# A change to a kernel

A Trainium2 kernel in raw Bass. Each change is traced through the code before it is run; then its result is given, and at the end why.

## The inputs

The reference program's inputs, by name, type and shape:

~~~text
L0_attn_x: float32 [4, 1024, 512]
L0_attn_norm1_w: float32 [512]
L0_attn_wq: float32 [512, 256]
L0_attn_wk: float32 [512, 256]
L0_attn_wv: float32 [512, 512]
L0_attn_w_ig: float32 [512, 8]
L0_attn_b_ig: float32 [8]
L0_attn_w_fg: float32 [512, 8]
L0_attn_b_fg: float32 [8]
L0_attn_w_og: float32 [512, 512]
L0_attn_mh_w: float32 [512]
L0_attn_w_out: float32 [512, 512]
L0_attn_norm2_w: float32 [512]
L0_attn_w_gate: float32 [512, 2048]
L0_attn_w_up: float32 [512, 2048]
L0_attn_w_down: float32 [2048, 512]
L0_ffn_lut: float32 [16]
L0_ffn_gate_idx: int32 [1376, 512]
L0_ffn_up_idx: int32 [1376, 512]
L0_ffn_down_idx: int32 [512, 1376]
~~~

## The kernel

This version passes the check below. Parts that the changes do not touch are left out, as marked.

~~~python
import concourse.bass as bass
from concourse import mybir
from contextlib import ExitStack
import numpy as np
P = 128
D = 512
KT = D // P
H = 8
DQ = 32
DV = 64
VS = DV + 1
G = 2
HG = H // G
BATCH, SEQ = 4, 1024
TOK = 512
NB = TOK // P
HALVES = SEQ // TOK
# ... lines 18 to 24 left out
UNITS = NB * G
# ... lines 26 to 78 left out
class Steps:
    def __init__(self, sem, per_pass, names, credit=0, ahead=0):
        self.sem, self.per_pass, self.names, self.credit, self.ahead = sem, per_pass, names, credit, ahead
    def of(self, at, k, name):
        n = len(self.names)
        step = self.names.index(name) + 1
        b, half = at
        const = (half * self.per_pass) * n + step + self.credit + self.ahead * n
        if isinstance(k, int):
            const, k = const + k * n, None
        value = b * (HALVES * self.per_pass * n) + const
        return value if k is None else value + k * n
    def before(self, at):
        return self.of(at, 0, self.names[0]) - 1
class FirstAhead(Steps):
    def __init__(self, sem, per_pass, names, early, credit=0):
        Steps.__init__(self, sem, per_pass, names, credit)
# ... lines 96 to 103 left out
class Tiles:
    def __init__(self, sems, per_pass, done):
        self.gate = Steps(sems["pe_gate"], per_pass, ["done"], credit=done)
        self.up = Steps(sems["pe_up"], per_pass, ["done"], credit=2 + done)
        self.down = Steps(sems["pe_down"], per_pass, ["done"], credit=2 + done)
        self.tanh = Steps(sems["act_tanh"], per_pass, ["done"], credit=done)
        self.hid = Steps(sems["act_hid"], per_pass, ["hi"], credit=done)
        self.gated = Steps(sems["vec_gate"], per_pass, ["done"], credit=1 + done)
        self.hm = Steps(sems["vec_hm"], per_pass, ["done"], credit=1 + done)
        self.low = Steps(sems["pool_hid"], per_pass, ["lo"], credit=1 + done)
def program(nc, x, w_attn, w_gates, norm1, b_gates, mh_w, norm2, w_mlp, lut, idx, out):
# ... lines 115 to 117 left out
    with ctx:
        def sb(name, shape, dt=f32):
            return ctx.enter_context(nc.sbuf_tensor(name, shape, dt))
        def sem(name):
            return ctx.enter_context(nc.semaphore(name))
        mlp_parts = nc.dram_tensor("mlp_parts", (NM, P, 6 * D), f32, kind="Internal").ap()
# ... lines 124 to 129 stand in the diff
        with nc.sbuf_tensor("look_w", [P, 16, D], f32) as look_w:
            pass
        with nc.sbuf_tensor("raw_mlp", [P, 4, 4 * D], f32) as raw_mlp:
            pass
        WVO = [sb(f"vo_w_{s}", [P, 2, KT, D], f32r) for s in ("hi", "lo")]
        WO = [sb(f"out_w_{s}", [P, KT, D], f32r) for s in ("hi", "lo")]
        WG = sb("gates_w", [P, KT, 2, 2 * H], f32r)
        with nc.sbuf_tensor("va_second", [P, NB * H * VS], f32) as va_second:
# ... lines 138 to 140 left out
        with nc.sbuf_tensor("first_rows", [P, 12, D], f32) as first_rows:
            pass
        W3 = sb("gud", [P, 2, 3, 2, D], f32r)
        XN = [sb(f"xn_{i}", [P, NB, D]) for i in range(2)]
        XH = [[sb(f"act{i}_{s}", [P, KT, TOK], f32r) for s in ("hi", "lo")] for i in range(2)]
        th = sb("th", [P, TOK])
        hm = sb("hm", [P, TOK])
# ... lines 148 to 154 stand in the diff
        ar = sb("ar", [P, HG, P])
        ex = sb("ex", [P, HG, P])
        ct = sb("ct", [P, HG, P])
        vw = sb("vw", [P, 2, HG, VS])
        tt = sb("tt", [P, HG, VS])
        hr = sb("hr", [P, H, VS])
        hn = sb("hn", [P, H, DV])
        kv = sb("kv", [P, G, HG, VS])
        kvc = sb("kvc", [P, G, VS])
        MX = sb("MX", [P, H, P], f32r)
        AL = sb("AL", [P, TOK], f32r)
        mhl = sb("mhl", [P, TOK])
# ... lines 167 to 202 left out
        def ah(at):
            flat = (hr if here(at, SECOND) else hn)[0:H, :, :].rearrange("p a b -> p (a b)")
            return flat[:, 0:TOK].bitcast(f32r)
        def qn(at, i):
            if here(at, SECOND):
                return th[:, i % 2 * H * DQ:(i % 2 + 1) * H * DQ]
            return vw[:, :, :, :].rearrange("p a b c -> p (a b c)")[:, i % 2 * H * DQ:(i % 2 + 1) * H * DQ]
        def va_(at):
# ... lines 211 to 218 stand in the diff
        ix = raw_gu[:, 0, :].rearrange("p (a n) -> p a n", a=2).bitcast(i32)
        yz = raw_gu[:, 1, :].rearrange("p (a n) -> p a n", a=2)
        xn_first = first_rows[:, 0:NB, :]
        ar2, ex2, ct2, qbd2 = [first_rows[:, NB + i, :].rearrange("p (h n) -> p h n", h=HG) for i in range(4)]
# ... lines 223 to 229 left out
        ACC = [ctx.enter_context(nc.psum_tensor(f"acc{i}", [P, D], f32)) for i in range(NB)]
        GB = ctx.enter_context(nc.psum_tensor("gate_bank", [P, TOK], f32))
        UB = ctx.enter_context(nc.psum_tensor("up_bank", [P, TOK], f32))
        A = ctx.enter_context(nc.psum_tensor("bank_a", [P, TOK], f32))
        B = ctx.enter_context(nc.psum_tensor("bank_b", [P, TOK], f32))
        AB = [B, A]
# ... lines 236 to 252 left out
        ld_wg = sem("ld_wg")
        ld_wr = [sem(f"ld_wr{i}") for i in range(2)]
# ... lines 255 to 260 stand in the diff
        look_b0 = sem("look_b0")
        look_act = sem("look_act")
# ... lines 263 to 282 left out
        pe_unit = FirstAhead(sem("pe_unit"), UNITS, ["exponents", "scores", "values", "state"], 2, credit=1)
        pe_hoT = Steps(sem("pe_hoT"), NB, ["done"])
        pe_out = Steps(sem("pe_out"), NB, ["done"])
        pe_h2T = Steps(sem("pe_h2T"), NB, ["done"])
# ... lines 287 to 293 stand in the diff
        act_hoT = Steps(sem("act_hoT"), NB, ["hi"])
        act_h2T = Steps(sem("act_h2T"), NB, ["hi"])
        act_xT = Steps(sem("act_xT"), NB, ["hi"], ahead=NB)
        ROWS = ["natural", "summed", "scaled", "biased", "m0", "g0", "cum", "a", "a_hi", "a_lo", "max", "m_hi", "m_lo",
# ... lines 298 to 303 stand in the diff
        vec_x1 = Steps(sem("vec_x1"), NB, ["x1", "stats", "mv", "ms", "ms2"])
        vec_h2 = Steps(sem("vec_h2"), NB, ["done"])
        vec_h2S = Steps(sem("vec_h2S"), NB, ["scaled"])
        vec_h2T = Steps(sem("vec_h2T"), NB, ["lo"], credit=1)
# ... lines 308 to 310 left out
        vec_xT = Steps(sem("vec_xT"), NB, ["lo"], ahead=NB)
        vec_out = Steps(sem("vec_out"), NB, ["done"], credit=1)
        pool_mx = Steps(sem("pool_mx"), NB, ["done"], credit=1)
        act_qbd = Steps(sem("act_qbd"), UNITS, ["h0", "h1", "h2", "h3"])
        pool_vw = Steps(sem("pool_vw"), UNITS, ["done"])
# ... lines 316 to 318 left out
        vec_rest = Steps(sem("vec_rest"), 2 * NB, ["done"], credit=1 - BATCH * HALVES * 2 * NB)
# ... lines 320 to 329 left out
        MLP = Tiles(tile_sems, NM, 0)
        GHO = Tiles(tile_sems, NF, BATCH * HALVES * (NM - NF))
        POOL_CONSTS = 14
        IDENT_DONE = 3
        FIRST, SECOND, TAIL = (0, 0), (0, 1), (BATCH, 0)
        def here(at, place):
            return isinstance(at[0], int) and at == place
        def previous(at):
            return at[0], at[1] - 1
# ... lines 339 to 376 left out
        def pick(at, u, even, odd):
            return odd if here(at, FIRST) and u % 2 else even
        def xt_bank(at, i):
            return ACC[2 + i % 2] if here(at, FIRST) else (B, A, GB, UB)[i]
        def ho_bank(at, i):
# ... lines 382 to 387 stand in the diff
            return WQ[s] if kind == 0 else WVO[s][:, kind - 1, :, :] if kind < 3 else WO[s]
        def loads(of, at, t):
# ... lines 390 to 392 left out
            done = BATCH * HALVES * (NM - NF) // 2
# ... lines 394 to 397 left out
        def tiles_left(e, steps, at):
            if not here(at, FIRST):
                e.wait_ge(steps.sem, steps.before(previous(at)))
        def wait(e, steps, at, k, name="done"):
            e.wait_ge(steps.sem, steps.of(at, k, name))
        block = ctx.enter_context(nc.Block())
        @block.sync
        def _(sp):
# ... lines 406 to 413 left out
            for dst, src in ((n1[:], norm1), (lt[:], lut), (n2[:], norm2), (gb[:], b_gates)):
                sp.dma_start(dst, src).then_inc(ld_const, 16)
            sp.dma_start(raw_dn[:, 0:KT * 2 * H], w_gates).then_inc(ld_wg, 16)
            def load_w(kind):
                for z in range(2):
                    dst = XN[1][:, 2 * z:2 * z + 2, :].rearrange("p k n -> p (k n)") if kind == 1 else raw_gu[:, z, :]
                    sp.dma_start(dst, w_attn[2 * kind + z]).then_inc((ld_wv if kind == 1 else ld_wr)[z], 16)
# ... lines 421 to 428 left out
            def load_mlp(m):
                dst = raw_part(m).rearrange("p g n -> p (g n)")
                sp.dma_start(dst, w_mlp[m]).then_inc(ld_mlp[m % 4], 16)
# ... lines 432 to 441 left out
            def load_gu(of, at, t):
                z = slot(of, at, t)
                sp.wait_ge(of.up.sem, of.up.of(at, t, "done") - 2)
                src = (mlp_parts if of is MLP else ghost_parts)[t, :, 0:4 * D]
                sp.dma_start(W3[:, z, 0:2, :, :].rearrange("p g z n -> p (g z n)").bitcast(f32), src).then_inc(ld_gu[z], 16)
            def load_dn(of, at, t):
                z = slot(of, at, t)
                sp.wait_ge(of.down.sem, of.down.of(at, t, "done") - 2)
                src = (mlp_parts if of is MLP else ghost_parts)[t, :, 4 * D:6 * D]
                sp.dma_start(W3[:, z, 2, :, :].rearrange("p z n -> p (z n)").bitcast(f32), src).then_inc(ld_dn[z], 16)
# ... lines 452 to 462 left out
            def store_xt(n, parts):
                for s in range(2):
                    src = parts[s][:, :, :].rearrange("p k n -> p (k n)").bitcast(f32)
                    if isinstance(n, int):
                        dst = xt_parts[n, s]
                    else:
                        dst = xt_parts[bass.ds(n, 1), s].rearrange("a p n -> (a p) n")
                    sp.dma_start(dst, src).then_inc(st_xt, 16)
# ... lines 471 to 476 stand in the diff
            sp.dma_start(xn_first, rows_of(x, TOK)).then_inc(ld_x[1], 16)
# ... lines 478 to 482 left out
            load_w(3)
# ... lines 484 to 489 stand in the diff
            wait(sp, pe_v, SECOND, NB - 1)
# ... lines 491 to 497 left out
            def tiles(at):
                b, half = at
                mb = previous(at)
# ... lines 501 to 506 stand in the diff
                            store_dn(t - 1)
                        if 1 <= t and t + 3 < NM:
                            load_mlp(t + 3)
                    elif t + 1 < NM:
                        load_gu(MLP, mb, t + 1)
                    elif here(at, TAIL):
# ... lines 513 to 518 left out
                    if t == 0 and not here(at, SECOND):
                        wait(sp, vec_out, previous(mb), NB - 1)
                        sp.sem_inc(sp_passed, 1)
                        first = (b * HALVES + half) * TOK + -2 * TOK
                        sp.dma_start(rows_of(mlp_rows, first), XN[1 - half][:]).then_inc(st_mlp[1 - half], 16)
                        if not here(at, TAIL):
                            pair_stored(sp, at, span_of(kind)[0] - 1)
                            sp.sem_inc(sp_passed, 1)
                            reload_vo(2)
# ... lines 528 to 533 stand in the diff
                            reload_vo(1)
                        upto = uppers_by(kind, t) if t == NM - 1 else uppers_by(kind, t - 1) if t else 0
# ... lines 536 to 538 left out
                    if here(at, TAIL):
# ... lines 540 to 544 left out
                    if t == 11:
                        wait(sp, vec_x1, at, NB - 1, "x1")
                        sp.sem_inc(sp_passed, 1)
                        sp.dma_start(rows_of(x1_rows, (b * HALVES + half) * TOK), XN[half][:]).then_inc(st_x1, 16)
# ... lines 549 to 566 left out
            sp.wait_ge(ld_vo[0], 32 + 32 * HALVES * (BATCH - 1))
            sp.wait_ge(ld_vo[1], 32 * HALVES * (BATCH - 1))
            sp.wait_ge(st_xt, 32 * (BATCH * HALVES - 1))
            sp.wait_ge(st_x1, 16 * BATCH * HALVES)
            blocks = [(BATCH + n // HALVES, n % HALVES) for n in range(BATCH * HALVES)]
            for n, at in enumerate(blocks):
                half = at[1]
                for t in range(NF):
# ... lines 575 to 587 left out
                    if t == 3:
                        if n:
                            wait(sp, vec_out, blocks[n - 1], NB - 1)
                            sp.dma_start(rows_of(out, (n - 1) * TOK), rest[1 - half]).then_inc(st_out[1 - half], 16)
# ... lines 592 to 597 left out
                    if t == 5:
                        sp.wait_ge(vec_rest.sem, vec_rest.before(at))
                        sp.dma_start(rest[2], rows_of(x1_rows, n * TOK)).then_inc(ld_rest[1], 16)
                    if t == 6:
# ... lines 602 to 604 left out
                        sp.dma_start(rest[3], rows_of(mlp_rows, n * TOK)).then_inc(ld_rest[2], 16)
# ... lines 606 to 613 left out
        def _(pe):
            pe.sem_inc(pe_unit.sem, 1)
            pe.sem_inc(MLP.up.sem, 2)
            pe.sem_inc(MLP.down.sem, 2)
            def split(dst, lhs, rhs, first=True, last=True):
                for k, (l, r) in enumerate(zip(lhs, rhs)):
                    for n, (a, c) in enumerate(((0, 0), (0, 1), (1, 0))):
                        mm = pe.matmul(dst, l[a], r[c], start=first and k == 0 and n == 0,
# ... lines 622 to 626 left out
            def toks(i):
                return slice(i * P, (i + 1) * P)
            def proj(at, n, begin=0, end=3 * KT):
# ... lines 630 to 639 left out
                elif n < 2:
                    wait(pe, vec_xT, previous(at), NB - 2 + n, "lo")
# ... lines 642 to 647 left out
                for c in range(begin, end):
                    k, (a, w) = c // 3, ((0, 0), (0, 1), (1, 0))[c % 3]
                    mm = pe.matmul(pj_bank(at, n)[:], XH[at[1]][a][:, k, toks(i)], w_part(w, kind)[:, k, :],
                                   start=c == 0, stop=c == 3 * KT - 1)
                if end == 3 * KT:
                    mm.then_inc((pe_qk, pe_v, pe_o)[kind].sem, 1)
            def transposes(dst, srcs, stage):
                for k, s in enumerate(srcs):
                    mm = pe.transpose(dst[:, k * P:(k + 1) * P], s, ident[:])
                mm.then_inc(stage.sem, 1)
# ... lines 658 to 664 stand in the diff
                           + [kn_(at)[:, i, g * P:(g + 1) * P] for g in range(G)], pe_qkT)
            def unit_1(at, u):
                j, g = u // G, u % G
# ... lines 668 to 672 left out
                elif here(at, FIRST):
                    if u >= 2:
                        wait(pe, vec_unit, at, u - 2, "heads")
                elif u >= 4 and u % 2 == 1 or u == 3:
                    wait(pe, vec_hoT, at, u // 2 - 1, "lo")
                else:
# ... lines 679 to 699 stand in the diff
                mm.then_inc(pe_unit.sem, 1)
            def unit_3(at, u):
                j, g = u // G, u % G
                wait(pe, vec_unit, at, u, "before")
                wait(pe, pool_vw, at, u)
                for h in range(HG):
                    mm = pe.matmul(pick(at, u, B, ACC[1])[h * DQ:(h + 1) * DQ, 0:VS], kn_(at)[:, j, g * P + h * DQ:g * P + (h + 1) * DQ],
                                   vw[:, u % 2, h, :], start=True, stop=True, tile_position=(0, h * DQ))
                mm.then_inc(pe_unit.sem, 1)
            def ho_T(at, i):
                wait(pe, vec_norm, at, i, "gated")
                if not here(at, FIRST):
                    wait(pe, vec_unit, at, min(2 * i + 2, UNITS - 1), "heads")
                elif i == 0:
                    wait(pe, vec_rows, SECOND, 0, "summed")
# ... lines 715 to 721 stand in the diff
                wait(pe, vec_hoT, at, NB - 1, "lo")
                if here(at, FIRST):
                    if i == 0:
                        wait(pe, vec_unit, at, UNITS - 1, "update")
                        wait(pe, act_v, SECOND, NB - 1)
                        pe.wait_ge(pool_w, 2)
                elif i == 0:
                    wait(pe, vec_unit, at, UNITS - 1, "update")
                elif i >= 2:
                    wait(pe, vec_x1, at, i - 2, "x1")
                split((ACC[i] if here(at, FIRST) else AB[i % 2])[:], [pair(XH[at[1]], S_, k, toks(i)) for k in range(KT)],
# ... lines 733 to 743 left out
            def x_T(at, i, src):
# ... lines 745 to 747 left out
                elif here(at, FIRST):
                    if i >= 2:
                        wait(pe, vec_xT, at, i - 2, "lo")
                elif i < 2:
                    wait(pe, vec_h2S, at, i + 2, "scaled")
                else:
                    wait(pe, MLP.gated if i == 2 else MLP.hm, previous(at), NM - 1)
                transposes(xt_bank(at, i), [src[:, i, k * P:(k + 1) * P] for k in range(KT)], pe_xT)
            def gate(of, at, t, act, stage=None):
                z = slot(of, at, t)
                if of is MLP and here(at, FIRST):
                    pe.wait_ge(mlp_lo[0], t + 1)
# ... lines 760 to 766 stand in the diff
                    if of is MLP:
                        wait(pe, vec_h2T, at, NB - 1, "lo")
                        if not stage:
                            wait(pe, vec_xT, at, NB - 1, "lo")
                    elif here(at, TAIL):
                        wait(pe, vec_xT, previous(at), NB - 1, "lo")
                    else:
                        n = (at[0] - BATCH) * HALVES + at[1]
                        pe.wait_ge(ld_xt[n % 2], 32 * ((n + 1) // 2))
                    pe.sem_inc(pe_passed, 1)
                split(GB[:], [(W3[:, z, 0, 0, toks(k)], W3[:, z, 0, 1, toks(k)]) for k in range(KT)],
# ... lines 778 to 786 left out
            def down(of, at, t, last):
# ... lines 788 to 800 left out
                wait(pe, of.low, at, t, "lo")
                for i in range(NB):
                    mm = pe.matmul(ACC[i][:], HH[1][:, toks(i)], W3[:, z, 2, 0, :], start=False, stop=t == last)
                mm.then_inc(of.down.sem, 1)
            def gates(at):
                if here(at, FIRST):
                    pe.wait_ge(vec_w, KT)
                wait(pe, vec_xT, previous(at), NB - 1, "lo")
# ... lines 809 to 811 left out
                for k in range(KT):
                    pe.matmul(UB[0:4 * H, :], WG[:, k, :, :], XH[at[1]][0][:, k, :], start=k == 0, stop=False)
                    mm = pe.matmul(UB[0:2 * H, :], WG[:, k, 0, :], XH[at[1]][1][:, k, :], start=False, stop=k == KT - 1)
                mm.then_inc(pe_gates.sem, 1)
            def natural(at):
                wait(pe, act_gates, at, 0, "logits")
                pe.sem_inc(pe_passed, 1)
                for i in range(NB):
                    mm = pe.transpose(UB[:, i * 4 * H:(i + 1) * 4 * H], gts(at)[:, toks(i)], ident[0:4 * H, 0:4 * H])
                mm.then_inc(pe_gates.sem, 1)
            def gate_rows(at):
                wait(pe, act_gates, at, 0, "log")
                if here(at, SECOND):
                    wait(pe, vec_hoT, FIRST, NB - 2, "lo")
                pe.sem_inc(pe_passed, 1)
                for i in range(NB):
                    mm = pe.transpose(UB[0:40, toks(i)], gt[:, i, :], ident[:])
                mm.then_inc(pe_gates.sem, 1)
            def factors(at):
# ... lines 831 to 835 left out
                for g in range(G):
                    c = NB * RW + g * NB
                    mm = pe.matmul(UB[:, c:c + NB], rep[:, g * HG:(g + 1) * HG, :], rwe[0:H, P - 1::P],
# ... lines 839 to 907 left out
            for u in range(UNITS):
                if u + 1 < UNITS:
                    unit_1(FIRST, u + 1)
                if u == 0:
                    gates(SECOND)
                elif u < 7:
# ... lines 914 to 922 stand in the diff
                if u in (3, 5, 7):
                    ho_T(FIRST, u // 2 - 1)
# ... lines 925 to 956 left out
        def _(act):
            def x_T(at, i):
                wait(act, pe_xT, at, i)
                if not here(at, PRE) and not here(at, FIRST):
                    wait(act, MLP.up, previous(at), NM - 1)
                act.activation(XH[1 - at[1] % 2][0][:, :, i * P:(i + 1) * P], xt_bank(at, i)[:].rearrange("p (k n) -> p k n", k=KT),
                               ACT.Copy).then_inc(act_xT.sem, 1)
            def tanh(of, at, t, stage=None):
# ... lines 965 to 967 left out
                act.wait_ge(of.hm.sem, of.hm.of(at, t, "done") - 1)
                act.activation(th[:], GB[:], ACT.Tanh, scale=0.5).then_inc(of.tanh.sem, 1)
            def hid(of, at, t):
                wait(act, of.hm, at, t)
                act.wait_ge(of.down.sem, of.down.of(at, t, "done") - 1)
                act.activation(HH[0][:], hm[:], ACT.Copy).then_inc(of.hid.sem, 1)
# ... lines 974 to 1046 left out
            def upper(at, n):
# ... lines 1048 to 1050 left out
                act.activation(pair[:, 0, :].bitcast(f32r), level_of(n, 2), ACT.Copy).then_inc(ghost_hi, 1)
# ... lines 1052 to 1059 left out
            def logits(at):
# ... lines 1061 to 1063 left out
                act.activation(gts(at)[:, :], UB[0:4 * H, :], ACT.Copy).then_inc(act_gates.sem, 1)
# ... lines 1065 to 1072 left out
            def gate_rows(at):
# ... lines 1074 to 1076 left out
                elif here(at, SECOND):
                    act.wait_ge(pe_unit.sem, pe_unit.before(at))
                else:
                    act.wait_ge(st_mlp[1 - at[1]], at[0] * 16)
                act.activation(rows(at)[1], UB[32:40, :], ACT.Copy).then_inc(act_gates.sem, 1)
            def a_high(at):
                wait(act, vec_rows, at, 0, "a_hi")
                act.activation(AL[64:64 + H, :], ah(at).bitcast(f32), ACT.Copy).then_inc(act_gates.sem, 1)
# ... lines 1085 to 1088 left out
            def qk(at, i):
# ... lines 1090 to 1094 left out
                elif not here(at, SECOND):
                    act.wait_ge(pe_unit.sem, pe_unit.before(at))
                act.activation(qn(at, i), bank[:, 0:H * DQ], ACT.Copy, scale=R1[:, 1, i:i + 1]).then_inc(act_qk.sem, 1)
# ... lines 1098 to 1107 stand in the diff
                    act.wait_ge(pool_ones, 1)
                act.activation(va_(at)[:, i * H * VS:(i + 1) * H * VS].rearrange("p (h d) -> p h d", h=H)[:, :, 0:DV],
                               pj_bank(at, NB + i)[:].rearrange("p (h d) -> p h d", h=H), ACT.Copy,
# ... lines 1111 to 1118 left out
            def front(at):
# ... lines 1120 to 1147 left out
                    o(at, i)
                if here(at, FIRST):
# ... lines 1150 to 1165 stand in the diff
                if u == 0:
                    wait(act, pe_gates, at, 0, "factors")
                act.activation(pick(at, u, ex, ex2)[:, :, :], pick(at, u, ar, ar2)[:, :, :], ACT.Exp).then_inc(act_unit.sem, 1)
            def ho_T(at, i):
                wait(act, pe_hoT, at, i)
                act.activation(XH[at[1]][0][:, :, i * P:(i + 1) * P], ho_bank(at, i)[:].rearrange("p (k n) -> p k n", k=KT),
                               ACT.Copy).then_inc(act_hoT.sem, 1)
            def units_first():
                at = SECOND
                qbd_(FIRST, 0)
# ... lines 1176 to 1181 stand in the diff
                        ho_T(FIRST, u // 2 - 2)
                    if u == 1:
                        logits(at)
                    if u == 2:
                        qk(at, 0)
# ... lines 1187 to 1194 stand in the diff
                        v(at, u - 6)
                ho_T(FIRST, 2)
# ... lines 1197 to 1203 left out
                for part in (0, 1):
                    mlp_hi_(0, part)
                exps(at)
                for i in range(NB):
# ... lines 1208 to 1210 left out
                    act.activation(XH[0][0][:, :, i * P:(i + 1) * P], ct[:, :, :] if i % 2 else qbd[:, :, :],
                                   ACT.Copy).then_inc(act_h2T.sem, 1)
# ... lines 1213 to 1215 left out
                for part in (0, 1):
                    mlp_hi_(1, part)
            def tiles(at):
                mb = previous(at)
                stage = None if here(at, TAIL) else at
                def h2_T(i):
                    wait(act, vec_h2S, at, i, "scaled")
# ... lines 1223 to 1230 stand in the diff
                        if here(at, SECOND) and t >= 2:
                            mlp_hi_(t, 1)
                    tanh(MLP, mb, t, stage)
                    if stage and t < UNITS:
# ... lines 1235 to 1242 left out
                    if looks(at) and not stage:
                        if t == 0:
                            act.wait_ge(ld_vo[0], 32 + 32 * HALVES * (BATCH - 1))
                            act.wait_ge(ld_vo[1], 32 * HALVES * (BATCH - 1))
# ... lines 1247 to 1254 stand in the diff
                        ho_T(at, NB - 1)
                    if looks(at):
# ... lines 1257 to 1264 left out
            with act.Fori(1, BATCH) as b:
                for half in range(HALVES):
# ... lines 1267 to 1278 left out
        def _(dve):
# ... lines 1280 to 1308 left out
            def gates_lo():
                for k in range(KT):
                    dve.wait_ge(act_w, k + 1)
                    dve.scalar_tensor_tensor(WG[:, k, 1, :], raw_dn[:, k * 2 * H:(k + 1) * 2 * H], n1[:, k:k + 1],
                                             WG[:, k, 0, :].bitcast(f32), ALU.mult, ALU.subtract).then_inc(vec_w, 1)
# ... lines 1314 to 1377 left out
                dve.wait_ge(of.low.sem, of.low.of(at, t, "lo") - 1)
# ... lines 1379 to 1400 left out
            def h2_scale(at, i):
# ... lines 1402 to 1405 left out
                dst = ct if i % 2 else qbd
                src = ACC[i] if here(at, FIRST) else AB[i % 2]
                dve.tensor_tensor(dst[:, :, :], src[:].rearrange("p (k n) -> p k n", k=KT),
                                  n2[:].unsqueeze(2).to_broadcast([P, KT, P]), ALU.mult).then_inc(vec_h2S.sem, 1)
            def h2_lo(at, i):
                dst = ct if i % 2 else qbd
# ... lines 1412 to 1420 left out
            def gate_sums(at):
                row.n[at[1]] = 0
                wait(dve, pe_gates, at, 0, "natural")
                both = UB[:, 0:NB * 4 * H].rearrange("p (i s n) -> p i s n", i=NB, s=2)
# ... lines 1425 to 1461 left out
            def gate_factors(at):
# ... lines 1463 to 1468 left out
                row(at, "keys", dve.tensor_tensor(rw[32:32 + H, :].rearrange(blocks, j=NB),
                                                  a_.rearrange(blocks, j=NB), end, ALU.subtract))
                row(at, "bound", dve.tensor_tensor(rw[64:64 + H, :], g_, mx[:, 1:], ALU.subtract))
                row(at, "carry", dve.tensor_copy(gcar[:], g_[:, TOK - 1:TOK]))
            def row_factors(at):
                wait(dve, pe_gates, at, 0, "factors")
                row(at, "factors", dve.tensor_copy(rn[:], UB[:, 0:NB * RW + G * NB]))
            def open_gate(at, i):
                wait(dve, act_o, at, i)
                if i == 0:
                    wait(dve, act_gates, at, 0, "exps")
                    wait(dve, vec_rows, at, 0, "factors")
                    if here(at, SECOND):
# ... lines 1482 to 1487 stand in the diff
                    ln_square(FIRST)
# ... lines 1489 to 1497 stand in the diff
                    x_T(FIRST, 1)
# ... lines 1499 to 1510 left out
            def unit_1(at, u):
                wait(dve, pe_unit, at, u, "exponents")
# ... lines 1513 to 1528 left out
            def weights(at, u):
                wait(dve, act_unit, at, u, "exp")
                wait(dve, pe_unit, at, u, "scores")
                dve.tensor_tensor(pick(at, u, ct, ct2)[:, :, :],
                                  pick(at, u, B, ACC[1])[:].rearrange("p (h n) -> p h n", h=HG),
                                  pick(at, u, ex, ex2)[:, :, :], ALU.mult).then_inc(vec_unit.sem, 1)
            def unit_2(at, u):
                j, g = u // G, u % G
                wait(dve, pe_unit, at, u, "values")
                if u:
                    wait(dve, vec_unit, at, u - 1, "state")
                dve.tensor_tensor(tt[:, :, :], pick(at, u, B, ACC[1])[:, 0:HG * VS].rearrange("p (h n) -> p h n", h=HG),
                                  factor(j, 0, g * HG, HG, VS), ALU.mult).then_inc(vec_unit.sem, 1)
                wait(dve, vec_unit, at, u, "before")
                dve.tensor_tensor(hr[:, g * HG:(g + 1) * HG, :],
                                  pick(at, u, A, ACC[0])[:].rearrange("p (h n) -> p h n", h=HG)[:, :, 0:VS],
                                  tt[:, :, :], ALU.add).then_inc(vec_unit.sem, 1)
            def unit_3(at, u):
                j, g = u // G, u % G
                wait(dve, pe_unit, at, u, "state")
# ... lines 1549 to 1553 left out
                dve.tensor_tensor(kv[:, g, :, :], kvc[:, g, :].unsqueeze(1).to_broadcast([P, HG, VS]),
                                  bdm[:].unsqueeze(2).to_broadcast([P, HG, VS]), ALU.mult).then_inc(vec_unit.sem, 1)
            def norm_1(at, j):
# ... lines 1557 to 1571 left out
                wait(dve, act_unit, at, min(2 * j + 2, UNITS - 1) if here(at, FIRST) else 2 * j + 1, "exp")
# ... lines 1573 to 1585 left out
            def ho_T(at, j):
                wait(dve, act_hoT, at, j, "hi")
                dve.tensor_tensor(XH[at[1]][1][:, :, j * P:(j + 1) * P], ho_bank(at, j)[:].rearrange("p (k n) -> p k n", k=KT),
                                  XH[at[1]][0][:, :, j * P:(j + 1) * P].bitcast(f32), ALU.subtract)\
                    .then_inc(vec_hoT.sem, 1)
            def clear_state(at):
                dve.wait_ge(pe_unit.sem, pe_unit.before(at))
                dve.memset(kv[:, :, :, :], 0.0).then_inc(vec_const, 1)
                dve.memset(kvc[:, :, :], 0.0).then_inc(vec_const, 1)
                dve.wait_ge(vec_const, at[0] * 2 + (9))
            def units_first():
                at = FIRST
                clear_state(at)
                unit_1(at, 0)
                for u in range(UNITS):
# ... lines 1601 to 1606 stand in the diff
                        norm_2(at, u // 2 - 1)
                    unit_2(at, u)
# ... lines 1609 to 1949 left out
~~~

## The check

Each version is built for the chip and then run in the instruction-level simulator with its race detector on. The run must end, and the outputs must be finite and agree with the reference within bounds. A version can fail by a data race, a semaphore race, a deadlock, NaN or inf, wrong values, a read of memory that it has not written, or a refusal by the build. The simulator fills memory that was never written with NaN and refuses most reads of bytes that still belong to an earlier tile. The race detector takes semaphore waits and drains, with what follows from them, as order. Queue order serves between TensorE's matmuls and transposes, except in the row-tile case below; on another engine it does not order a compute instruction's write after an earlier compute instruction's read, whatever the distance. It also counts as data races, when nothing orders them, two engines on one PSUM bank and 32-partition quadrant, reads included; two matmuls from different row tiles of one tiling mode into one bank and quadrant; and two Pool instructions in which different Q7 cores both read or both write the same 16 partitions, the cores being counted from each operand's start partition. A wait on an engine's compute instruction covers its earlier compute instructions. Most reads of SBUF or PSUM bytes last written under another tensor's name are refused, padding included.

## Change 1, to the kernel above

~~~diff
--- before.py
+++ after.py
@@ -124,6 +124,7 @@
         ghost_parts = nc.dram_tensor("ghost_parts", (NFP, P, 6 * D), f32, kind="Internal").ap()
         xt_parts = nc.dram_tensor("xt_parts", (BATCH * HALVES, 2, P, KT * TOK), f32, kind="Internal").ap()
         vo_parts = nc.dram_tensor("vo_parts", (2, 2, P, KT * D), f32, kind="Internal").ap()
+        qk_parts = nc.dram_tensor("qk_parts", (4, NB, P, G * P), f32, kind="Internal").ap()
         x1_rows = nc.dram_tensor("x1_rows", (BATCH * SEQ, D), f32, kind="Internal").ap()
         mlp_rows = nc.dram_tensor("mlp_rows", (BATCH * SEQ, D), f32, kind="Internal").ap()
         WQ = [sb(f"qk_w_{s}", [P, KT, D], f32r) for s in ("hi", "lo")]
@@ -148,7 +149,8 @@
         with nc.sbuf_tensor("kn_first", [P, NB, H * DQ], f32) as kn_first:
             pass
         HH = [sb(f"hidden_{s}", [P, TOK], f32r) for s in ("hi", "lo")]
-        qkT = sb("qkT", [P, 2, G, TOK])
+        qT = sb("qT", [P, G, TOK])
+        stack = sb("stack", [P, 2, 2, HG * P], f32r)
         kn = sb("kn", [P, NB, H * DQ])
         va = sb("va", [P, NB * H * VS + P - VS])
         qbd = sb("qbd", [P, HG, P])
@@ -211,8 +213,8 @@
             return va_second if here(at, SECOND) else va
         def kn_(at):
             return kn_first if here(at, FIRST) else kn
-        def qkT_of(at):
-            return qkT_first if here(at, FIRST) else qkT
+        def qT_of(at):
+            return qkT_first[:, 0, :, :] if here(at, FIRST) else qT
         qkT_first = first_rows[:, 8:12, :].rearrange("p (z g) n -> p z g n", z=2)
         rwe = ex[:, :, :].rearrange("p a b -> p (a b)")
         to = [th, hm]
@@ -255,6 +257,8 @@
         ld_wv = [sem(f"ld_wv{i}") for i in range(2)]
         ld_vo = [sem(f"ld_vo{i}") for i in range(2)]
         st_vo = sem("st_vo")
+        st_qk = [sem(f"st_qk{i}") for i in range(2)]
+        ld_qk = [sem(f"ld_qk{i}") for i in range(2)]
         ld_idx = [sem(f"ld_idx{i}") for i in range(2)]
         st_w = sem("st_w")
         st_pad = sem("st_pad")
@@ -287,7 +291,7 @@
         pe_xT = Steps(sem("pe_xT"), NB, ["done"], ahead=NB)
         act_gates = Steps(sem("act_gates"), 1, ["logits", "tanh_i", "tanh_f", "exp", "log", "f_rows", "a_hi", "exps0", "exps1", "exps"])
         act_qk = Steps(sem("act_qk"), NB, ["q", "k"])
-        act_qkT = Steps(sem("act_qkT"), NB, ["q", "k"])
+        act_qkT = Steps(sem("act_qkT"), NB, ["part", "done"])
         act_v = Steps(sem("act_v"), NB, ["done"])
         act_o = Steps(sem("act_o"), NB, ["done"])
         act_unit = Steps(sem("act_unit"), UNITS, ["exp"])
@@ -298,6 +302,7 @@
                 "inter", "keys", "bound", "carry", "factors"]
         vec_rows = Steps(sem("vec_rows"), 1, ROWS)
         vec_o = Steps(sem("vec_o"), NB, ["done"])
+        vec_qkT = Steps(sem("vec_qkT"), NB, ["lo"], credit=-NB)
         vec_unit = FirstAhead(sem("vec_unit"), UNITS, ["masked", "weights", "before", "heads", "update", "state"], 1)
         vec_norm = Steps(sem("vec_norm"), NB, ["size", "floor", "inverse", "divided", "squares", "sums", "mean", "scaled", "gated"])
         vec_hoT = Steps(sem("vec_hoT"), NB, ["lo"])
@@ -382,6 +387,10 @@
             return A if not here(at, FIRST) else UB if i < NB - 1 else GB
         def pj_bank(at, n):
             return ACC[2 + n % 2] if here(at, SECOND) and n < 2 * NB else AB[n % 2]
+        def stacked(at, chunks):
+            return at[0] * (HALVES * NB * 16) + ((at[1] - 1) * NB // 2 + chunks) * 32
+        def stack_loaded(at, u):
+            return at[0] * (HALVES * NB * 96) + ((at[1] - 1) * NB + u // 2 + 1) * 96
         def raw_w(kind, k):
             return XN[1][:, k, :] if kind == 1 else raw_gu[:, k // 2, (k % 2) * D:(k % 2 + 1) * D]
         def w_part(s, kind):
@@ -471,6 +480,22 @@
             def load_xt(n, s):
                 dst = XH[n % 2][s][:, :, :].rearrange("p k n -> p (k n)").bitcast(f32)
                 sp.dma_start(dst, xt_parts[n, s]).then_inc(ld_xt[n % 2], 16)
+            def store_qk(at, i):
+                wait(sp, vec_qkT, at, i, "lo")
+                for part in range(2):
+                    src = stack[:, i % 2, part, :].bitcast(f32).rearrange("p (z n) -> p z n", z=2)
+                    sp.dma_start(qk_parts[part::2, i].rearrange("z p n -> p z n"), src).then_inc(st_qk[i % 2], 16)
+            def load_qk(at, u):
+                i, g = u // G, u % G
+                if u < 2:
+                    sp.wait_ge(st_qk[u], stacked(at, NB // 2))
+                else:
+                    wait(sp, pe_unit, at, u - 2, "scores")
+                for r, parts in enumerate((slice(0, 3, 2), slice(0, 4, 3), slice(1, 3))):
+                    dst = stack[r * DQ:(r + 1) * DQ, u % 2, :, :].bitcast(f32).rearrange("d z (h n) -> d z h n", h=HG)
+                    src = qk_parts[parts, i, :, g * P:(g + 1) * P].rearrange("z (h d) n -> d z h n", h=HG)
+                    for z in range(2):
+                        sp.dma_start(dst[:, z], src[:, z]).then_inc(ld_qk[u % 2], 16)
             for kind in (0, 1):
                 load_w(kind)
             sp.dma_start(mhb[:], mh_w).then_inc(ld_mh, 16)
@@ -484,6 +509,10 @@
             store_vo(2)
             wait(sp, vec_xT, FIRST, NB - 1, "lo")
             store_xt(1, XH[1])
+            for i in range(NB):
+                store_qk(SECOND, i)
+            for u in range(2):
+                load_qk(SECOND, u)
             wait(sp, vec_norm, FIRST, NB - 1, "gated")
             sp.dma_start(XN[1][:], xn_first).then_inc(ld_copy, 16)
             sp.wait_ge(st_vo, 64)
@@ -501,6 +530,8 @@
                 kind = look_kind(at)
                 stored = span_of(kind)[0]
                 for t in range(NM):
+                    if not here(at, TAIL) and 1 <= t < UNITS - 1:
+                        load_qk(at, t + 1)
                     if here(at, SECOND):
                         store_gu(t)
                         if t:
@@ -528,6 +559,10 @@
                             wait(sp, vec_xT, mb, NB - 1, "lo")
                             sp.sem_inc(sp_passed, 1)
                             store_xt(b * HALVES + half, XH[half])
+                            for i in range(NB):
+                                store_qk(at, i)
+                            for u in range(2):
+                                load_qk(at, u)
                     if looks(at):
                         if t == NM - 1 and kind < 2:
                             sp.wait_ge(look_vec, in_vec(at, span_of(kind)[1] - 1, STEPS_V))
@@ -658,7 +693,9 @@
             def q_k_T(at, i):
                 wait(pe, act_qk, at, i, "k")
                 if i:
-                    wait(pe, act_qkT, at, i - 1, "k")
+                    wait(pe, act_qkT, at, i - 1, "done")
+                    if not here(at, FIRST):
+                        wait(pe, vec_qkT, at, i - 1, "lo")
                 else:
                     tiles_left(pe, MLP.gated, at)
                 transposes(GB, [qn(at, i)[:, g * P:(g + 1) * P] for g in range(G)]
@@ -679,21 +716,27 @@
                     wait(pe, vec_unit, at, u - 1, "heads")
                 pe.matmul(pick(at, u, A, ACC[0])[:], AL[:, toks(j)], MX[:, g * HG:(g + 1) * HG, :], start=True, stop=True)\
                     .then_inc(pe_unit.sem, 1)
-                wait(pe, act_qbd, at, u, "h3")
-                wait(pe, act_qkT, at, NB - 1, "k")
                 if here(at, FIRST):
+                    wait(pe, act_qbd, at, u, "h3")
+                    wait(pe, act_qkT, at, NB - 1, "done")
                     if u >= 2:
                         wait(pe, vec_unit, at, u - 2, "update")
-                elif u:
+                    pe.matmul(pick(at, u, B, ACC[1])[:], qkT_first[:, 1, g, toks(j)], pick(at, u, qbd, qbd2)[:, :, :],
+                              start=True, stop=True).then_inc(pe_unit.sem, 1)
+                    return
+                pe.wait_ge(ld_qk[u % 2], stack_loaded(at, u))
+                if u:
                     wait(pe, vec_unit, at, u - 1, "update")
-                pe.matmul(pick(at, u, B, ACC[1])[:], qkT_of(at)[:, 1, g, toks(j)], pick(at, u, qbd, qbd2)[:, :, :], start=True, stop=True)\
-                    .then_inc(pe_unit.sem, 1)
+                for h in range(HG):
+                    mm = pe.matmul(B[:, toks(h)], stack[0:3 * DQ, u % 2, 1, toks(h)], stack[0:3 * DQ, u % 2, 0, toks(h)],
+                                   start=True, stop=True)
+                mm.then_inc(pe_unit.sem, 1)
             def unit_2(at, u):
                 j, g = u // G, u % G
                 wait(pe, vec_unit, at, u, "weights")
                 if u >= 2:
                     wait(pe, vec_unit, at, u - 2, "state")
-                pe.matmul(pick(at, u, B, ACC[1])[:, 0:HG * VS], qkT_of(at)[:, 0, g, toks(j)], kv[:, g, :, :], start=True, stop=True)
+                pe.matmul(pick(at, u, B, ACC[1])[:, 0:HG * VS], qT_of(at)[:, g, toks(j)], kv[:, g, :, :], start=True, stop=True)
                 for h in range(HG):
                     c = (j * H + g * HG + h) * VS
                     mm = pe.matmul(pick(at, u, A, ACC[0])[:, h * P:h * P + VS], pick(at, u, ct, ct2)[:, h, :], va_(at)[:, c:c + VS], start=True, stop=True)
@@ -715,7 +758,8 @@
                 elif i < NB - 1:
                     wait(pe, vec_hoT, at, i - 1, "lo")
                 else:
-                    wait(pe, act_qkT, SECOND, NB - 1, "k")
+                    wait(pe, act_qkT, SECOND, NB - 1, "done")
+                    wait(pe, vec_qkT, SECOND, NB - 1, "lo")
                 f = hn[:, :, :].rearrange("p h d -> p (h d)")
                 transposes(ho_bank(at, i), [f[:, k * P:(k + 1) * P] for k in range(KT)], pe_hoT)
             def out_proj(at, i):
@@ -760,7 +804,8 @@
                 else:
                     pe.wait_ge(ld_gu[z], loads(of, at, t))
                 if t == 0 and stage:
-                    wait(pe, act_qkT, stage, NB - 1, "k")
+                    wait(pe, act_qkT, stage, NB - 1, "done")
+                    wait(pe, vec_qkT, stage, NB - 1, "lo")
                 else:
                     wait(pe, of.gated, at, t - 1)
                 if t == 0:
@@ -914,9 +959,9 @@
                     proj(SECOND, u - 1, 0, 9)
                 if u == 2:
                     natural(SECOND)
+                unit_2(FIRST, u)
                 if 3 <= u < 7:
                     q_k_T(SECOND, u - 3)
-                unit_2(FIRST, u)
                 if 0 < u < 7:
                     proj(SECOND, u - 1, 9)
                 unit_3(FIRST, u)
@@ -1098,10 +1143,15 @@
                 act.activation(kn_(at)[:, i, :], bank[:, H * DQ:], ACT.Copy, scale=R1[:, 0, i:i + 1]).then_inc(act_qk.sem, 1)
             def qkT_(at, i):
                 wait(act, pe_qkT, at, i)
-                for z in range(2):
-                    act.activation(qkT_of(at)[:, z, :, i * P:(i + 1) * P],
-                                   GB[:, z * G * P:(z + 1) * G * P].rearrange("p (g n) -> p g n", g=G),
-                                   ACT.Copy).then_inc(act_qkT.sem, 1)
+                both = GB[:, :].rearrange("p (z g n) -> p z g n", z=2, g=G)
+                if here(at, FIRST):
+                    for z in range(2):
+                        act.activation(qkT_first[:, z, :, i * P:(i + 1) * P], both[:, z], ACT.Copy).then_inc(act_qkT.sem, 1)
+                    return
+                if i >= 2:
+                    act.wait_ge(st_qk[i % 2], stacked(at, i // 2))
+                act.activation(stack[:, i % 2, 0, :], GB[:], ACT.Copy).then_inc(act_qkT.sem, 1)
+                act.activation(qT[:, :, i * P:(i + 1) * P], both[:, 0], ACT.Copy).then_inc(act_qkT.sem, 1)
             def v(at, i):
                 wait(act, pe_v, at, i)
                 if i == 0 and here(at, SECOND):
@@ -1150,16 +1200,11 @@
                     weights_hi(3)
             def qbd_(at, u):
                 j, g = u // G, u % G
-                if here(at, FIRST):
-                    if u >= 2:
-                        wait(act, pe_unit, at, u - 2, "scores")
-                elif u:
-                    wait(act, pe_unit, at, u - 1, "scores")
-                else:
-                    wait(act, vec_h2T, previous(at), NB - 1, "lo")
-                wait(act, act_qkT, at, j, "q")
+                if u >= 2:
+                    wait(act, pe_unit, at, u - 2, "scores")
+                wait(act, act_qkT, at, j, "part")
                 for h in range(HG):
-                    act.activation(pick(at, u, qbd, qbd2)[:, h, :], qkT_of(at)[:, 0, g, j * P:(j + 1) * P], ACT.Copy,
+                    act.activation(pick(at, u, qbd, qbd2)[:, h, :], qkT_first[:, 0, g, j * P:(j + 1) * P], ACT.Copy,
                                    scale=bdm[:, h:h + 1]).then_inc(act_qbd.sem, 1)
             def unit(at, u):
                 wait(act, vec_unit, at, u, "masked")
@@ -1176,6 +1221,8 @@
                 qbd_(FIRST, 1)
                 for u in range(UNITS):
                     unit(FIRST, u)
+                    if u in (4, 5, 6, 7):
+                        qkT_(at, u - 4)
                     if u + 2 < UNITS:
                         qbd_(FIRST, u + 2)
                     if u in (4, 6):
@@ -1187,8 +1234,6 @@
                     if u == 3:
                         qk(at, 1)
                         gate_logs(at)
-                    if u in (4, 5, 6, 7):
-                        qkT_(at, u - 4)
                     if u in (4, 5):
                         qk(at, u - 2)
                     if u in (6, 7):
@@ -1223,8 +1268,6 @@
                     wait(act, pe_out, at, i)
                     act.activation(XH[at[1]][0][:, :, i * P:(i + 1) * P], ct[:, :, :] if i % 2 else qbd[:, :, :],
                                    ACT.Copy).then_inc(act_h2T.sem, 1)
-                if stage:
-                    qbd_(at, 0)
                 for t in range(NM):
                     if t:
                         hid(MLP, mb, t - 1)
@@ -1247,8 +1290,6 @@
                         look_up(at, PLANS[look_kind(at)][t][1])
                     if not stage:
                         continue
-                    if t + 1 < UNITS:
-                        qbd_(at, t + 1)
                     if t in (2, 4, 6):
                         ho_T(at, t // 2 - 1)
                     if t == 8:
@@ -1482,6 +1523,10 @@
                         dve.wait_ge(st_x1, 16)
                 dve.scalar_tensor_tensor(og(at[1])[:, i, :], to[i % 2][:], 1.0, mhb[:], ALU.add, ALU.mult)\
                     .then_inc(vec_o.sem, 1)
+            def qkT_lo(at, i):
+                wait(dve, act_qkT, at, i, "done")
+                dve.tensor_tensor(stack[:, i % 2, 1, :], GB[:], stack[:, i % 2, 0, :].bitcast(f32), ALU.subtract)\
+                    .then_inc(vec_qkT.sem, 1)
             def front(at):
                 gate_sums(at)
                 if here(at, FIRST):
@@ -1489,9 +1534,15 @@
                     ln_apply(FIRST, xn_first, 1)
                     weights_lo(2)
                 else:
+                    qkT_lo(at, 0)
+                    qkT_lo(at, 1)
                     dve.wait_ge(st_mlp[1 - at[1]], at[0] * 16)
                 gate_sum(at)
+                if not here(at, FIRST):
+                    qkT_lo(at, 2)
                 gate_maxima(at)
+                if not here(at, FIRST):
+                    qkT_lo(at, 3)
                 gate_factors(at)
                 if here(at, FIRST):
                     x_T(FIRST, 0)
@@ -1601,6 +1652,8 @@
                     if u + 1 < UNITS:
                         unit_1(at, u + 1)
                     weights(at, u)
+                    if u in (4, 5, 6, 7):
+                        qkT_lo(SECOND, u - 4)
                     if u in (2, 4, 6):
                         norm_1(at, u // 2 - 1)
                     if u in (3, 5, 7):
~~~

### Trace

1. Hunks in order.
 - DRAM `qk_parts` (4, NB, 128, 256) is added.
 - `qkT` (8 KiB a partition) becomes `qT` (4 KiB) and f32r `stack` (8 KiB). `qT_of` replaces `qkT_of`.
 - `st_qk`, `ld_qk` (two each) and `vec_qkT` are added; the `act_qkT` steps become `"part"`, `"done"`.
 - `stacked` and `stack_loaded` give counts. SP gains `store_qk` and `load_qk`, called after `store_xt(1, ...)`, at tile 0, and at tiles 1 to 6.
 - PE: `q_k_T`, `unit_1`, `ho_T` and `gate` change waits; scores become four K=96 matmuls into bank B; `q_k_T` moves behind `unit_2` in the first pass.
 - ACT: `qkT_` writes `stack` and `qT`; `qbd_` remains for FIRST only and `qkT_` moves up.
 - DVE: `qkT_lo` is added in `front` and `units_first`.

2. Space and overlays. Growth is 4 KiB; the total cannot be formed. `kn_first` is 4·256·4 = 4096 bytes and the following `HH` is 2·2048 = 4096 bytes, so that overlay ends before `qT`. `first_rows` (24 KiB) lies over `W3` (2·3·2·512·4 = 24 KiB). The new tensors meet neither.

3. Store counts. One `store_qk` adds 32 to `st_qk[i % 2]`; a pass adds 64 per slot. `stacked((0,1), 2)` = (0+2)·32 = 64. `stacked((1,0), 2)` = 128 + (-2+2)·32 = 128, which equals 64 + 64. `stacked((1,1), 2)` = 192. All agree.
 ACT's `stacked(at, i // 2)` for i = 2, 3 is 32 in SECOND: chunk i-2 is stored. Could a later store fill the count? Store i+2 waits on `vec_qkT`, which follows that ACT wait. It cannot.

4. Load counts. One `load_qk` is 3·2 DMAs, 96. `stack_loaded(SECOND, 0)` = 96 and u=7 gives 384. For (1,0), u=0: 768 - 384 + 96 = 480 = 384 + 96. Within a pass the next load on a slot waits for `"scores"` of u-2, after PE's wait on the earlier count, so there two loads never share a count; loads 0 and 1 of the next pass wait on `st_qk`, behind PE's `q_k_T` of that pass. `vec_qkT` with credit -4 gives i+1 in SECOND and 4+i+1 in (1,0). These agree.

5. Values. `qk_parts[part::2, i]` puts q_hi, q_lo, k_hi, k_lo at 0, 1, 2, 3. The loads pick (0,2), (0,3), (1,2): hi·hi, q_hi·k_lo, q_lo·k_hi on partitions 0-31, 32-63, 64-95, with `z` 0 for q and 1 for k. A head's 32 rows come from `(h d)`. The matmul gives [key token, query token] in columns `toks(h)`, the layout the block-diagonal product had. Chunk i = u//G matches j. All 96 rows and both slots are written before the read.

6. Does `start=True` four times in bank B spoil a head? The Trainium skill's PSUM page says it clears bits over the bank, not data. Each head is one complete matmul on its own columns, so nothing later accumulates there. All four start at row 0, so no second row tile enters.

7. Stack hazards. Load 0 waits `st_qk[0]`, load 1 `st_qk[1]`, and `store_qk(3)` has already waited for `"lo"` of chunk 3; DMA reads, ACT writes and DVE writes of `stack` are behind. Load u=1 reads chunk 0, stored on `st_qk[0]`; SP waited on that in load 0.
 Next pass: ACT writes slot 0 after `pe_qkT`, and PE's order puts that after the scores of units 6 and 7. `qkT_lo(2)` rewrites slot 0 after ACT's wait on the store. DRAM reuse follows the same chain. Closed.

8. Bank GB. ACT reads twice, then DVE waits `"done"`, then PE waits both `act_qkT` and `vec_qkT` before chunk i+1. `ho_T(FIRST, 3)`, also on GB, and `gate` at t = 0 carry both waits. ACT and DVE never overlap on the bank.

9. First-pass order. PE at u=3 issues `q_k_T(0)`; ACT at u=4 runs `unit(4)` then `qkT_(0)`; DVE at u=4 runs `weights(4)` then `qkT_lo(0)`; PE at u=4 runs `unit_2(4)`, needing `weights(4)`, then `q_k_T(1)`, needing `qkT_lo(0)`. No cycle.
 At u=6, `qkT_(2)` needs SP's store of chunk 0. Printed SP waits before it concern FIRST's `vec_xT`; the DVE `front(FIRST)` shows `x_T(FIRST, 0)` and `x_T(FIRST, 1)`, before the units. At u=7, `qkT_lo(3)` has `q_k_T(3)` from PE u=6. `qk(at, 2)` still follows `qkT_(0)` on ACT, so the reuse of `th` keeps its order.

10. Later passes. `qkT_(at, 2)` waits for a store that SP issues at tile 0, while `front` is still running. Can SP be stuck? Before it come a load gated on the previous pass, `vec_out` of two passes back, `pair_stored`, and `vec_xT`, which `gates` needs anyway. `front` already waits on the `st_mlp` store of that same tile 0, so SP is there. DVE runs `qkT_lo(0)` and `(1)` before `st_mlp`, then 2 and 3. PE's and ACT's order within `front` is left out; no printed line forms a cycle.

11. SP in tiles: `load_qk(at, t + 1)` for t = 1 waits scores of unit 0; t = 6 waits unit 5 and loads unit 7. It stands before `load_gu(t + 1)`, which tile t does not need. All eight units are loaded: 0 and 1 at tile 0 (in SECOND before the tiles), 2 to 7 here.

12. Waits lost with `act_qbd`. Unit 0 of later passes used it to cover bank B and `ct`. For B, the last earlier users are the projections on `AB`; n=11 lands in A, n=10 in B. The exponents matmul into A comes before the removed wait, so its own cover of ACT's n=11 read also covers n=10. Its lines are left out.
 For `ct`, `weights` waits for `act_unit` "exp"; ACT runs `tanh` of tile 0 before the unit, and PE's `gate` waited `vec_h2T`, after `h2_lo`. `qbd` no longer has a unit reader there. `qT` is covered because `"done"` precedes `"lo"`, the store and `ld_qk`.

13. Legality. `qkT_lo` has one PSUM and one SBUF input. DMAs touch SBUF and DRAM only, keep partitions in dim 0 on the SBUF side, and move 32 partitions with four 512-byte runs. `stack` arrives through an f32 bitcast, as does `W3`, which feeds f32r matmuls. K=96 from partition 0 stays within the array.

14. Forecast. No printed line leaves a hazard open. The riskiest new access is the DMA load into `stack` over the staging chunks; `sp.wait_ge(st_qk[u], stacked(at, NB // 2))`, after the four `vec_qkT` waits, closes it. The residual risk is the unseen order within `front` and the unseen space total. The version is expected to pass.

Verdict before the run: it passes the check (chance of passing: 75 in 100).

### Result

The version passed the check. It also gave the right result on a Trainium2 chip.

## Why change 1 passed

A near version failed with a semaphore race:

~~~text
SemaphoreRace: Activation (I-10543) waits for semaphore $141 st_qk >= 32, which can be met by SP (I-88) (incremented it to 16), SP (I-89) (incremented it to 32) and also by SP (I-91) (incremented it to 48), SP (I-92) (incremented it to 64): on hardware the wait may pass after either.
~~~

From that version to this one:

~~~diff
--- before.py
+++ after.py
@@ -258,5 +258,5 @@
         ld_vo = [sem(f"ld_vo{i}") for i in range(2)]
         st_vo = sem("st_vo")
-        st_qk = sem("st_qk")
+        st_qk = [sem(f"st_qk{i}") for i in range(2)]
         ld_qk = [sem(f"ld_qk{i}") for i in range(2)]
         ld_idx = [sem(f"ld_idx{i}") for i in range(2)]
@@ -389,5 +389,5 @@
             return ACC[2 + n % 2] if here(at, SECOND) and n < 2 * NB else AB[n % 2]
         def stacked(at, chunks):
-            return at[0] * (HALVES * NB * 32) + ((at[1] - 1) * NB + chunks) * 32
+            return at[0] * (HALVES * NB * 16) + ((at[1] - 1) * NB // 2 + chunks) * 32
         def stack_loaded(at, u):
             return at[0] * (HALVES * NB * 96) + ((at[1] - 1) * NB + u // 2 + 1) * 96
@@ -485,9 +485,9 @@
                 for part in range(2):
                     src = stack[:, i % 2, part, :].bitcast(f32).rearrange("p (z n) -> p z n", z=2)
-                    sp.dma_start(qk_parts[part::2, i].rearrange("z p n -> p z n"), src).then_inc(st_qk, 16)
+                    sp.dma_start(qk_parts[part::2, i].rearrange("z p n -> p z n"), src).then_inc(st_qk[i % 2], 16)
             def load_qk(at, u):
                 i, g = u // G, u % G
                 if u < 2:
-                    sp.wait_ge(st_qk, stacked(at, NB - 1 + u))
+                    sp.wait_ge(st_qk[u], stacked(at, NB // 2))
                 else:
                     wait(sp, pe_unit, at, u - 2, "scores")
@@ -1150,5 +1150,5 @@
                     return
                 if i >= 2:
-                    act.wait_ge(st_qk, stacked(at, i - 1))
+                    act.wait_ge(st_qk[i % 2], stacked(at, i // 2))
                 act.activation(stack[:, i % 2, 0, :], GB[:], ACT.Copy).then_inc(act_qkT.sem, 1)
                 act.activation(qT[:, :, i * P:(i + 1) * P], both[:, 0], ACT.Copy).then_inc(act_qkT.sem, 1)
~~~

The easiest place to break is reuse of a staging slot in `stack`: `qkT_` reaches the rewrite of slot `i % 2` for chunk 2 while stores of chunks 0 and 1 may both be in flight. `act.wait_ge(st_qk[i % 2], stacked(at, i // 2))` keeps it right. In SECOND the value is 32 on `st_qk[0]`, and before that wait passes only the two DMAs of chunk 0 can raise that semaphore. Chunk 2, the next to raise it, is stored only after `wait(sp, vec_qkT, at, i, "lo")`, which follows `act_qkT` "done" and so the ACT wait itself.

The near version had one `st_qk` and `act.wait_ge(st_qk, stacked(at, i - 1))`, also 32 for chunk 2. `store_qk(1)` needs only `vec_qkT` of chunk 1, so nothing holds it behind that wait or behind the increments of chunk 0's stores, which the wait counts. The message fits: I-88 and I-89 reach 32, but I-91 and I-92 can supply increments too; they are likely the two DMAs of chunk 1. No chip run of the near version is shown.

The message reports the fault, and the Trainium skill's DMA page gives the rule: each slot in flight needs its own semaphore, because early engine completions of a later DMA can fill the count of an earlier one. The two DMAs of one chunk may share theirs, since each wait is for their whole count.

The trace in hindsight. The forecast was right. Step 3 decided it: it asked whether a later store could fill the count of 32 and closed that with the `vec_qkT` wait, which is the fault of the near version. Step 13 is false in part: its DMAs "move 32 partitions with four 512-byte runs" holds for `load_qk` only; each `store_qk` DMA moves 128 partitions, with two runs of 256 fp32, 1024 bytes. Step 3 also has a wrong index: the next store to raise the semaphore that ACT waits on for chunk i is that of chunk i itself, not "Store i+2"; its conclusion stands. Step 12's cover for bank B rested on left-out lines, step 10 on the unseen order in `front`, and step 2 could form no space total. The pass settles these for the build and the checker; the correct chip run agrees.

To carry over. When a change adds double-buffered DMA stores, check for each wait on their semaphore whether the next slot's store is ordered neither after that wait nor after the increments that it counts; if so, give each slot its own semaphore or order that store after one of them.
